# A change to a kernel

A Trainium2 kernel in raw Bass. Each change is traced through the code before it is run; then its result is given, and at the end why.

## The inputs

From the reference program:

~~~python
kernel_name = 'mk_flamingo_gated_d1_seqx_r4_d77ec5'
~~~

The reference program's inputs, by name, type and shape:

~~~text
x: float32 [4, 512, 512]
itok_BxS_13_99985: int32 [4, 512]
ctx_2048: float32 [4, 512, 512]
g_xattn: float32 [1]
g_ffn: float32 [1]
L0_ffn_w_gate: float32 [2048, 512]
L0_ffn_w_up: float32 [2048, 512]
L0_ffn_w_down: float32 [512, 2048]
~~~

## The kernel

This version passes the check below. Parts that the changes do not touch are left out, as marked.

~~~python
from contextlib import ExitStack
import concourse.bass as bass
from concourse import mybir
F32 = mybir.dt.float32
F32R = mybir.dt.float32r
BF16 = mybir.dt.bfloat16
I32 = mybir.dt.int32
I8 = mybir.dt.int8
ALU = mybir.AluOpType
ACT = mybir.ActivationFunctionType
AX_X = mybir.AxisListType.X
P = 128
T = 2048
D = 512
F = 2048
E = 4
NT = T // P
DC = D // P
# ... lines 19 to 22 left out
NI = NT + E - 1
# ... lines 24 to 26 left out
Q_EPS = 1e-5
QB = 128.0
MAGIC = 12582912.0
HAD_SCALE = float(F) ** -0.5
C_ID, C_H, C_TRI, C_ONE, C_IOTA = 0, P, 2 * P, 3 * P, 4 * P
C_TOK, C_ROW = 5 * P, 5 * P + NT
C_PART, C_N = 5 * P + 2 * NT, 5 * P + 2 * NT + 4
def ds(i, n=1):
    return bass.ds(i, n)
class Steps:
    def __init__(self, eng, sem, base=0):
        self.eng, self.sem, self.base, self.n = eng, sem, base, 0
    def did(self, ins):
        ins.then_inc(self.sem, 1)
        self.n += 1
        return self.n
    def wait(self, number=None):
        self.eng.wait_ge(self.sem, self.base + (self.n if number is None else number))
def gated_moe_bitnet_kernel(nc, x, ids, ctxt, wgate, wup, wdown, gates, consts, out):
    with ExitStack() as persistent:
        def sb(name, shape, dt, stack=persistent):
            return stack.enter_context(nc.sbuf_tensor(name, shape, dt))
        def sem(name):
            return persistent.enter_context(nc.semaphore(name))
        cst = sb("cst", [P, C_N], F32)
        ident = cst[:, C_ID:C_ID + P]
        had = cst[:, C_H:C_H + P]
        xs = sb("xs", [P, NT, D], F32)
        wq = sb("wq", [P, 3, DC * F], BF16)
        order = sb("order", [P, NT], I32)
        gate_in = sb("gate_in", [P, 2], F32)
        tanh_g = sb("tanh_g", [P, 2], F32)
        wabs = sb("wabs", [P, 4], F32)
        wsum = sb("wsum", [P, 3], F32)
        wmean = sb("wmean", [P, 3], F32)
        wscale = sb("wscale", [P, 3], F32)
        gate_c = sb("gate_c", [P, 1], F32)
        up_c = sb("up_c", [P, 1], F32)
        down_c = sb("down_c", [P, 1], F32)
        spacer = sb("spacer", [P, 1], F32)
        neg_half = sb("neg_half", [P, 1], F32)
        item_stats = sb("item_stats", [P, 2, 6], F32)
        item_mv = sb("item_mv", [P, 2, 2], F32)
        item_var = sb("item_var", [P, 2], F32)
        item_rstd = sb("item_rstd", [P, 2], F32)
        ffn_stats = sb("ffn_stats", [P, 2, 6], F32)
        ffn_mv = sb("ffn_mv", [P, 2, 2], F32)
        ffn_var = sb("ffn_var", [P, 2], F32)
# ... lines 75 to 80 stand in the diff
        xrec = sb("xrec", [P, 2], F32)
        xqs = sb("xqs", [P, 2], F32)
        gate_s = sb("gate_s", [P, 2], F32)
        up_s = sb("up_s", [P, NT], F32)
        early = ExitStack()
        stage = sb("stage", [P, 4, 4 * D], F32, early)
        ct_hi = sb("ct_hi", [P, E * DC, D], F32R, early)
        ct_lo = sb("ct_lo", [P, E * DC, D], F32R, early)
        scratch = sb("scratch", [P, 4, D], F32, early)
# ... lines 90 to 94 left out
        xT_hi = sb("xT_hi", [P, D], F32R, early)
        xT_lo = sb("xT_lo", [P, D], F32R, early)
        aT_hi = sb("aT_hi", [P, D], F32R, early)
        aT_lo = sb("aT_lo", [P, D], F32R, early)
        idt = sb("idt", [P, NT], I32, early)
        member = sb("member", [P, E, NT], F32, early)
        total = sb("total", [P, E * NT], F32, early)
        incl = sb("incl", [P, E * NT], F32, early)
        excl = sb("excl", [P, E * NT], F32, early)
# ... lines 104 to 127 left out
        late = ExitStack()
# ... lines 129 to 141 left out
        yamax = sb("yamax", [P, 2], F32, late)
        yrec = sb("yrec", [P, 2], F32, late)
        yqs = sb("yqs", [P, 2], F32, late)
        out_s = sb("out_s", [P, NT], F32, late)
        res = sb("res", [P, 2, D], F32, late)
        late.close()
        bank = [persistent.enter_context(nc.psum_tensor(f"bank{b}", [P, 512], F32)) for b in range(8)]
        ps_xT, ps_h, ps_aT, ps_y, ps_rank, ps_order, ps_wsum = (bank[b] for b in (0, 1, 2, 3, 4, 5, 6))
        ps_y_last = bank[4]
        ps_gate, ps_up, ps_mT, ps_had, ps_down = bank[0], (bank[1], bank[2]), (bank[3], bank[5]), bank[4], (bank[6], bank[7])
        end_had = (ps_had, ps_up[0])
        in_ids, in_small, in_gate = sem("in_ids"), sem("in_small"), sem("in_gate")
        in_slot = [sem(f"in_slot{c}") for c in range(4)]
        gathered = [sem(f"gathered{t}") for t in range(7)]
        dve_step, pool_step, act_step = sem("dve_step"), sem("pool_step"), sem("act_step")
        member_set, rank_done, picks_set, order_done, order_set = map(
            sem, ("member_set", "rank_done", "picks_set", "order_done", "order_set"))
        tables_set, tanh_done = sem("tables_set"), sem("tanh_done")
        ct_hi_set, ct_lo_set = sem("ct_hi_set"), sem("ct_lo_set")
        stats_set, rstd_set, xn_set = sem("stats_set"), sem("rstd_set"), sem("xn_set")
        xT_done, xT_hi_set, xT_lo_set = sem("xT_done"), sem("xT_hi_set"), sem("xT_lo_set")
        h_done, sil_set, act_set = sem("h_done"), sem("sil_set"), sem("act_set")
# ... lines 164 to 170 stand in the diff
        factor_c_set = sem("factor_c_set")
        pick_tile_set, row_picks_set = sem("pick_tile_set"), sem("row_picks_set")
        xrec_set, yamax_set, yrec_set = map(sem, ("xrec_set", "yamax_set", "yrec_set"))
        xqT_set = sem("xqT_set")
        gate_done, up_done, sg_set, prod_set = sem("gate_done"), sem("up_done"), sem("sg_set"), sem("prod_set")
        mixed_set, mT_done, mT_set = sem("mixed_set"), sem("mT_done"), sem("mT_set")
        had_done, y_set = sem("had_done"), sem("y_set")
        yqs_set, yround_set, yq_set, yq_end_set = map(
            sem, ("yqs_set", "yround_set", "yq_set", "yq_end_set"))
        down_done, res_set, sum_done = sem("down_done"), sem("res_set"), sem("sum_done")
        neg_had_set, yq_end_act = sem("neg_had_set"), sem("yq_end_act")
        yqT_set = [sem(f"yqT_set{m}") for m in range(NQ)]
        stored = [sem("stored0"), sem("stored1")]
        res_free = sem("res_free")
# ... lines 185 to 187 left out
        def _(sp):
            sp.dma_start(idt[:, :], ids).then_inc(in_ids, 16)
            sp.dma_start(cst[:, :], consts).then_inc(in_small, 16)
            sp.dma_start(gate_in[:, :], gates).then_inc(in_gate, 16)
            for e in range(E):
                sp.dma_start(stage[:, e, :], ctxt[:, e, :]).then_inc(in_slot[e], 16)
            for w in range(3):
                for c in range(4):
# ... lines 196 to 204 stand in the diff
                    sp.wait_ge(up_done, NQ * (t - 1))
                sp.dma_start_transpose(xqT[:, t % 2, :, :], xq[:, t % 2, :]).then_inc(xqT_set, 16)
            def turn_y(t, m):
                if t == NT - 2:
                    sp.wait_ge((yq_end_set, yq_end_act)[m // 2], m % 2 + 1)
                elif t == NT - 1:
                    sp.wait_ge((yq_end_set, yq_end_act)[m % 2], 2 + m // 2 + 1)
                else:
                    sp.wait_ge(yq_set, t * NQ + (m + 1))
                if t >= 1:
                    sp.wait_ge(down_done, (t - 1) * NQ + (m + 1))
                sp.dma_start_transpose(yqT[:, m, :, :], yq[:, t % 2, 512 * m:512 * (m + 1)]).then_inc(yqT_set[m], 16)
# ... lines 217 to 232 left out
        def _(pool):
# ... lines 234 to 238 left out
            def gather(t):
                pool.indirect_dma_start(out=xs[:, t, :], out_offset=None, in_=x,
                                        in_offset=bass.IndirectOffsetOnAxis(ap=order[:, t:t + 1], axis=0),
                                        bounds_check=T - 1).then_inc(gathered[min(t, 6)], 16)
            def item_scale(k, n):
                b = k % 2
                pool.wait_ge(stats_set, k + 1)
                nc.gpsimd.tensor_scalar(item_var[:, b:b + 1], item_mv[:, b, 1:2], 1.0, LN_EPS, ALU.mult,
                                        ALU.add).then_inc(pool_step, 1)
# ... lines 248 to 330 left out
        def _(pe):
            def f32_transposes(bank_, src, done):
                for c in range(4):
                    last = nc.tensor.transpose(bank_[:, c * P:(c + 1) * P], src(c), ident)
# ... lines 335 to 342 left out
            for half in range(2):
                pe.wait_ge(picks_set, 2 + half)
                for t in range(NT // 2 * half, NT // 2 * (half + 1)):
                    last = nc.tensor.matmul(ps_wsum[:, 0:2 * NT], pick_row[:, t, :],
# ... lines 347 to 356 left out
            def product(bank_, lhs_hi, lhs_lo, e, done):
                last = None
                for c in range(DC):
                    cols = slice(c * P, (c + 1) * P)
                    for n, (l, r) in enumerate(((lhs_hi, ct_hi), (lhs_hi, ct_lo), (lhs_lo, ct_hi))):
                        last = nc.tensor.matmul(bank_[:, :], l[:, cols], r[:, ds(e * DC + c), :],
                                                start=(c == 0 and n == 0), stop=(c == DC - 1 and n == 2))
                last.then_inc(done, 1)
            def x_transposes(k, b):
                pe.wait_ge(xn_set, k + 1)
                f32_transposes(ps_xT, lambda c: xn[:, b, c * P:(c + 1) * P], xT_done)
            def up_product(k, b, first=False):
                e = expert_of(k)
                pe.wait_ge(ct_hi_set, e + 1)
                pe.wait_ge(ct_lo_set, e + 1)
                pe.wait_ge(xT_hi_set, k + 1)
                pe.wait_ge(xT_lo_set, k + 1)
                if not first:
                    pe.wait_ge(act_set, k)
                product(ps_h, xT_hi[:, :], xT_lo[:, :], e, h_done)
            def a_transposes(k):
                pe.wait_ge(act_set, k + 1)
                f32_transposes(ps_aT, lambda c: act[:, c * P:(c + 1) * P], aT_done)
            def down_product(k, bank_=ps_y):
                e = expert_of(k)
                pe.wait_ge(aT_hi_set, k + 1)
                pe.wait_ge(aT_lo_set, k + 1)
                product(bank_, aT_hi[:, :], aT_lo[:, :], e, y_done)
            spin(24)
            pe.wait_ge(stats_set, 1)
            spin(5)
            x_transposes(0, 0)
            spin(6)
            pe.wait_ge(tables_set, 1)
            up_product(0, 0, first=True)
# ... lines 392 to 412 stand in the diff
                q = t * NQ + n
                if not (isinstance(q, int) and q == 0):
                    pe.wait_ge(sg_set, q)
                for c in range(DC):
                    last = nc.tensor.matmul(ps_gate[:, :], xqT[:, b, c, :],
                                            wq[:, 0, c * F + 512 * n:c * F + 512 * (n + 1)],
                                            start=(c == 0), stop=(c == DC - 1))
                last.then_inc(gate_done, 1)
                if not (isinstance(q, int) and q < 2):
                    pe.wait_ge(prod_set, q - 1)
                for c in range(DC):
                    last = nc.tensor.matmul(ps_up[n % 2][:, :], xqT[:, b, c, :],
                                            wq[:, 1, c * F + 512 * n:c * F + 512 * (n + 1)],
                                            start=(c == 0), stop=(c == DC - 1))
                last.then_inc(up_done, 1)
# ... lines 428 to 433 left out
            def hadamard(t, n, bank_):
                pe.wait_ge(mT_set, t * NQ + n + 1)
                for c in range(4):
                    last = nc.tensor.matmul(bank_[:, c * P:(c + 1) * P], mT[:, n % 2, c, :], had, start=True, stop=True)
                last.then_inc(had_done, 1)
            def down_product_int(t, b, m):
                pe.wait_ge(yqT_set[m], t * 16 + 16)
                for g in range(4):
                    block_ = (m + 2) % NQ * 4 + g
                    last = nc.tensor.matmul(ps_down[b][:, :], yqT[:, m, g, :], wq[:, 2, block_ * D:(block_ + 1) * D],
                                            start=(m == 0 and g == 0), stop=(m == 3 and g == 3))
                last.then_inc(down_done, 1)
            def body(t, b, gu=True, had_=True, down=True, down_last=True):
                for n in range(NQ):
                    y_quarter, t_down, b_down = (down, t - 3, 1 - b) if n == 3 else (down_last, t - 4, b)
                    m = (n - 3) % NQ
                    if had_:
# ... lines 451 to 457 stand in the diff
                        if not (isinstance(q, int) and q == 0):
                            pe.wait_ge(y_set, q)
                        hadamard(t - 2, n, ps_had)
                    if y_quarter:
                        if m == 0 and not (isinstance(t, int) and t < 5):
                            pe.wait_ge(res_set, t - 4)
                        down_product_int(t_down, b_down, m)
# ... lines 465 to 468 left out
            def last_hadamard(p):
# ... lines 470 to 474 left out
                for c in range(4):
                    nc.tensor.matmul(end_had[p % 2][:, c * P:(c + 1) * P], mT[:, upper, c, :], had, start=True, stop=False)
                    last = nc.tensor.matmul(end_had[p % 2][:, c * P:(c + 1) * P], mT[:, lower, c, :],
                                            had if p % 2 else neg_had[:, :], start=False, stop=True)
                last.then_inc(had_done, 1)
            def drain():
                Z, A, B, C = NT - 4, NT - 3, NT - 2, NT - 1
# ... lines 482 to 515 left out
                down_product_int(A, A % 2, 3)
                for t in (B, C):
                    pe.wait_ge(res_set, t - 1)
                    for m in range(NQ):
                        down_product_int(t, t % 2, m)
            pe.wait_ge(wq_set, 8)
            for t in range(4):
# ... lines 523 to 530 stand in the diff
                    body(t + b, b)
            for t in range(NT - 2, NT):
                body(t, t % 2)
            drain()
        @block.scalar
        def _(act_e):
            act_e.wait_ge(in_gate, 16)
            nc.scalar.activation(tanh_g[:, :], gate_in[:, :], ACT.Tanh).then_inc(tanh_done, 1)
            nc.scalar.activation(item_var[:, :], gate_in[:, :], ACT.Silu).then_inc(act_step, 1)
            for e in range(E):
                act_e.wait_ge(in_slot[e], 16)
                nc.scalar.activation(ct_hi[:, e * DC:(e + 1) * DC, :].rearrange("p c n -> p (c n)"), stage[:, e, :],
                                     ACT.Copy).then_inc(ct_hi_set, 1)
                if e == 0:
                    act_e.wait_ge(pick_tile_set, 1)
                    act_e.wait_ge(in_small, 16)
                    nc.scalar.activation(pick_part[:, :, 1, :], pick_tile[:, :, :], ACT.Copy,
                                         scale=cst[:, C_PART:C_PART + 1]).then_inc(row_picks_set, 1)
            def x_upper(k, b):
                act_e.wait_ge(xT_done, k + 1)
                nc.scalar.activation(xT_hi[:, :], ps_xT[:, :], ACT.Copy).then_inc(xT_hi_set, 1)
            def silu_h(k):
                act_e.wait_ge(h_done, k + 1)
                nc.scalar.activation(sil, ps_h[:, :], ACT.Silu).then_inc(sil_set, 1)
            def a_upper(k):
                act_e.wait_ge(aT_done, k + 1)
                nc.scalar.activation(aT_hi[:, :], ps_aT[:, :], ACT.Copy).then_inc(aT_hi_set, 1)
            def weight_abs(w, c):
                act_e.wait_ge(in_slot[c], w * 16 + 32)
# ... lines 560 to 605 stand in the diff
                    act_e.wait_ge(yq_set, q - 1)
                nc.scalar.activation(y8[:, m % 2, :], y[:, b, 512 * m:512 * (m + 1)], ACT.Copy,
                                     scale=yqs[:, b:b + 1]).then_inc(yround_set, 1)
            def y_widen(t, b, m):
                act_e.wait_ge(yround_set, t * NQ + m + 1)
                nc.scalar.activation(yq[:, b, 512 * m:512 * (m + 1)], y8[:, m % 2, :], ACT.Copy).then_inc(yq_set, 1)
            def mT_evacuate(t, n):
                q = t * NQ + n
                act_e.wait_ge(mT_done, q + 1)
                if not (isinstance(q, int) and q < 2):
                    act_e.wait_ge(had_done, q - 1)
                nc.scalar.activation(mT[:, n % 2, :, :].rearrange("p c m -> p (c m)"), ps_mT[n % 2][:, :],
                                     ACT.Copy).then_inc(mT_set, 1)
            def y_evacuate(t, b, n, bank_):
                act_e.wait_ge(had_done, t * NQ + n + 1)
                nc.scalar.activation(y[:, b, 512 * n:512 * (n + 1)], bank_[:, :], ACT.Copy).then_inc(y_set, 1)
            def body(t, b, gu=True, had_=True, rnd=True, rnd_last=True, xt=True):
                for n in range(NQ):
                    rounding, t_rnd, b_rnd = (rnd, t - 3, 1 - b) if n >= 1 else (rnd_last, t - 4, b)
                    m = (n - 1) % NQ
                    if had_:
                        mT_evacuate(t - 2, n)
                    if rounding and n != 1:
                        y_round(t_rnd, b_rnd, m)
                    if gu:
                        q = t * NQ + n
                        act_e.wait_ge(gate_done, q + 1)
                        if not (isinstance(q, int) and q < 2):
                            act_e.wait_ge(prod_set, q - 1)
                        if n == 0:
                            act_e.wait_ge(factors_set, t + 1)
                        nc.scalar.activation(sg[:, n % 2, :], ps_gate[:, :], ACT.Silu,
                                             scale=gate_s[:, b:b + 1]).then_inc(sg_set, 1)
                    if rounding and n == 1:
                        act_e.wait_ge(yqs_set, t_rnd + 1)
                        y_round(t_rnd, b_rnd, m)
                    if rounding:
                        y_widen(t_rnd, b_rnd, m)
                    if xt and n == 0:
                        ln_normalise(t + 1, 1 - b)
                    if xt and n == 2:
                        ln_round(t + 1, 1 - b)
                    if had_:
                        y_evacuate(t - 2, b, n, ps_had)
# ... lines 650 to 654 left out
            def end_integers(t, m, i):
# ... lines 656 to 660 left out
                else:
                    act_e.wait_ge(yq_end_act, i - 1)
                nc.scalar.activation(y8[:, i % 2, :], y[:, b, 512 * m:512 * (m + 1)], ACT.Copy,
                                     scale=yqs[:, b:b + 1]).then_inc(yround_set, 1)
                act_e.wait_ge(yround_set, (NT - 2) * NQ + i + 1)
                act_e.wait_ge(yqT_set[m], t * 16 - 16)
                nc.scalar.activation(yq[:, b, 512 * m:512 * (m + 1)], y8[:, i % 2, :],
                                     ACT.Copy).then_inc(yq_end_act, 1)
            def drain():
                Z, A, B, C = NT - 4, NT - 3, NT - 2, NT - 1
# ... lines 671 to 678 left out
                act_e.wait_ge(yqs_set, A + 1)
# ... lines 680 to 695 left out
                last_y(2)
                last_y(3)
                end_integers(C, 1, 2)
                end_integers(C, 3, 3)
            def last_y(p):
                n = LAST_ORDER[p]
                act_e.wait_ge(had_done, (NT - 1) * NQ + p + 1)
# ... lines 703 to 711 stand in the diff
                    body(t + b, b)
            for t in range(NT - 2, NT):
                body(t, t % 2, xt=t < NT - 1)
                if t == NT - 2:
                    nc.scalar.activation(neg_had[:, :], had, ACT.Copy, scale=-1.0).then_inc(neg_had_set, 1)
            drain()
        @block.vector
        def _(dve):
            tt, ts, stt = nc.vector.tensor_tensor, nc.vector.tensor_scalar, nc.vector.scalar_tensor_tensor
            st = Steps(dve, dve_step)
            dve.wait_ge(in_ids, 16)
            for e in range(1, E):
                st.did(ts(member[:, e, :], idt[:, :], float(PER_EXPERT * e), None, ALU.is_ge))
            st.did(nc.vector.memset(incl[:, :], 1.0))
            st.wait()
            st.did(ts(member[:, 0, :], member[:, 1, :], -1.0, 1.0, ALU.mult, ALU.add))
            for e in range(1, E - 1):
                last = tt(member[:, e, :], member[:, e, :], member[:, e + 1, :], ALU.subtract)
            last.then_inc(member_set, 1)
            def ct_lower(e):
                dve.wait_ge(ct_hi_set, e + 1)
                hi = ct_hi[:, e * DC:(e + 1) * DC, :].rearrange("p c n -> p (c n)")
                lo = ct_lo[:, e * DC:(e + 1) * DC, :].rearrange("p c n -> p (c n)")
                tt(lo, stage[:, e, :], hi.bitcast(F32), ALU.subtract).then_inc(ct_lo_set, 1)
# ... lines 736 to 739 left out
            st.wait()
            st.did(nc.vector.tensor_tensor_scan(excl[:, :], incl[:, :], total[:, :], 0.0, ALU.mult, ALU.add))
            st.wait()
            st.did(tt(excl[:, :], excl[:, :], total[:, :], ALU.subtract))
            st.wait()
            pl = place[:, :, :].rearrange("p e t -> p (e t)")
            st.did(tt(pl, ps_rank[:, 0:64], excl[:, :], ALU.add))
            st.wait()
            st.did(tt(pl, pl, member[:, :, :].rearrange("p e t -> p (e t)"), ALU.mult))
            st.wait()
            st.did(nc.vector.tensor_reduce(pos[:, :], place[:, :, :].rearrange("p e t -> p t e"), AX_X, ALU.add))
            st.wait()
# ... lines 752 to 761 left out
            def row_picks(half):
                own = slice(NT // 2 * half, NT // 2 * (half + 1))
# ... lines 764 to 808 left out
            L, X = N_LEAD, N_LEAD + E - 1
# ... lines 810 to 820 left out
            def tile_of(k):
                if isinstance(k, int) and k < N_LEAD:
                    return k
                return dve.value_load(tile_tab[0:1, ds(k)], min_val=0, max_val=NT - 1)
            def rows(tau):
                return xs[:, ds(tau), :].rearrange("p a n -> p (a n)")
            def stats(k, b, s, tau=None):
                tau = tile_of(k) if tau is None else tau
                s.did(nc.vector.bn_stats(item_stats[:, b, :], rows(tau)))
                s.wait()
                nc.vector.memset(spacer[:, :], 0.0)
                nc.vector.bn_aggr(item_mv[:, b, :], item_stats[:, b, :]).then_inc(stats_set, 1)
            def normalise(k, b, tau=None):
                tau = tile_of(k) if tau is None else tau
                dve.wait_ge(rstd_set, k + 1)
                dve.wait_ge(stats_set, k + 1)
                ts(xn[:, b, :], rows(tau), item_mv[:, b, 0:1], item_rstd[:, b:b + 1], ALU.subtract,
                   ALU.mult).then_inc(xn_set, 1)
            def x_lower(k, b):
                dve.wait_ge(xT_hi_set, k + 1)
                tt(xT_lo[:, :], ps_xT[:, :], xT_hi[:, :].bitcast(F32), ALU.subtract).then_inc(xT_lo_set, 1)
            def act_mul(k):
                dve.wait_ge(sil_set, k + 1)
                tt(act, ps_h[:, :], sil, ALU.mult).then_inc(act_set, 1)
            def a_lower(k):
                dve.wait_ge(aT_hi_set, k + 1)
                tt(aT_lo[:, :], ps_aT[:, :], aT_hi[:, :].bitcast(F32), ALU.subtract).then_inc(aT_lo_set, 1)
            def update(k, bank_=ps_y, tau=None):
                tau = tile_of(k) if tau is None else tau
                dve.wait_ge(y_done, k + 1)
                stt(rows(tau), bank_[:, :], weight[:, ds(k)], rows(tau), ALU.mult, ALU.add).then_inc(item_done, 1)
            ct_lower(0)
            dve.wait_ge(gathered[0], 16)
            stats(0, 0, st)
            dve.wait_ge(gathered[1], 16)
# ... lines 856 to 864 left out
            dve.wait_ge(gathered[2], 16)
            stats(2, 0, st)
            a_lower(0)
            normalise(2, 0)
            def ln_stats(t, b, s):
                s.did(nc.vector.bn_stats(ffn_stats[:, b, :], rows(t)))
            def ln_aggregate(t, b, s):
                s.wait()
                nc.vector.memset(spacer[:, :], 0.0)
                nc.vector.bn_aggr(ffn_mv[:, b, :], ffn_stats[:, b, :]).then_inc(fstats_set, 1)
            def ln_max(t, b, s):
                dve.wait_ge(xn2_set, t + 1)
                return s.did(nc.vector.tensor_reduce(xmax[:, b:b + 1], xn2[:, b, :], AX_X, ALU.max,
                                                     apply_absolute_value=True))
            def ln_clip(b, s, max_step):
                s.wait(max_step)
                ts(xamax[:, b:b + 1], xmax[:, b:b + 1], Q_EPS, None, ALU.max).then_inc(xamax_set, 1)
            def ln_reciprocal(t, b):
                dve.wait_ge(xamax_set, t + 1)
                nc.vector.reciprocal(xrec[:, b:b + 1], xamax[:, b:b + 1]).then_inc(xrec_set, 1)
            def ln_quantise(t, b):
                dve.wait_ge(xround_set, t + 1)
# ... lines 887 to 953 stand in the diff
                return s.did(nc.vector.tensor_reduce(ymax_part[:, b, part:part + 1], y[:, b, 512 * first:512 * end],
                                                     AX_X, ALU.max, apply_absolute_value=True))
            def y_max_all(b, s, part_step, parts=2):
                s.wait(part_step)
                return s.did(nc.vector.tensor_reduce(ymax[:, b:b + 1], ymax_part[:, b, 0:parts], AX_X, ALU.max))
            def y_clip(t, b, s, max_step):
                dve.wait_ge(factors_set, t + 1)
                s.wait(max_step)
                ts(yamax[:, b:b + 1], ymax[:, b:b + 1], up_s[:, ds(t)], Q_EPS, ALU.mult, ALU.max).then_inc(yamax_set, 1)
            def y_reciprocal(t, b):
                dve.wait_ge(yamax_set, t + 1)
                nc.vector.reciprocal(yrec[:, b:b + 1], yamax[:, b:b + 1]).then_inc(yrec_set, 1)
            def multiply(t, b, n):
                dve.wait_ge(sg_set, t * NQ + (n + 1))
                dve.wait_ge(up_done, t * NQ + (n + 1))
                tt(prod[:, b, 4 * n:4 * n + 4, :].rearrange("p c m -> p (c m)"), ps_up[n % 2][:, :],
                   sg[:, n % 2, :], ALU.mult).then_inc(prod_set, 1)
# ... lines 971 to 981 left out
            def finish(t, b):
                dve.wait_ge(down_done, t * NQ + NQ)
                dve.wait_ge(res_free, t + 1)
                stt(res[:, b, :], ps_down[b][:, :], out_s[:, ds(t)], rows(t), ALU.mult, ALU.add).then_inc(res_set, 1)
            def body(t, b, s, gu=True, bf=True, ym=True, rnd=True, fin=True, ln=True, ln2=True):
                o = 1 - b
                for n in range(NQ):
# ... lines 989 to 994 left out
                    if bf:
                        if n == 0:
                            dve.wait_ge(prod_set, (t - 1) * NQ + NQ)
                        else:
                            s.wait(bfly_step)
                        if n == 2 and not (isinstance(t, int) and t < 3):
# ... lines 1001 to 1003 left out
                    if rnd and n == 0 and not gu:
                        y_step = y_max(t - 3, o, 1, (2, 4), s)
                    if rnd and n == 1:
# ... lines 1007 to 1013 left out
                            bfly_step = s.did(butterfly(o, n, 1))
                    if rnd and n == 0:
                        y_step = y_max_all(o, s, y_step)
                    if ln and n == 1:
                        max_step = ln_max(t + 1, o, s)
                    if ln2 and n == 3:
                        ln_stats(t + 2, b, s)
# ... lines 1021 to 1032 stand in the diff
                        ln_aggregate(t + 2, b, s)
                    if rnd and n == 0:
                        y_clip(t - 3, o, s, y_step)
            def y_integers(t, b, m):
                quarter = y[:, b, 512 * m:512 * (m + 1)]
                st.did(ts(quarter, quarter, yqs[:, b:b + 1], MAGIC, ALU.mult, ALU.add))
                st.wait()
                dve.wait_ge(yqT_set[m], t * 16 - 16)
                ts(yq[:, b, 512 * m:512 * (m + 1)], quarter, MAGIC, QB - 1, ALU.subtract,
                   ALU.min).then_inc(yq_end_set, 1)
            def end_scales(t, step, parts):
                b = t % 2
                step = y_max_all(b, st, step, parts)
                y_clip(t, b, st, step)
                y_reciprocal(t, b)
                dve.wait_ge(yrec_set, t + 1)
                ts(yqs[:, b:b + 1], yrec[:, b:b + 1], up_s[:, t:t + 1], QB, ALU.mult, ALU.mult).then_inc(yqs_set, 1)
                st.did(ts(out_s[:, t:t + 1], yamax[:, b:b + 1], down_c[:, :], None, ALU.mult))
            def drain():
                Z, A, B, C = NT - 4, NT - 3, NT - 2, NT - 1
# ... lines 1053 to 1055 left out
                step = y_max(A, A % 2, 1, (2, 4), st)
                level = st.did(butterfly(c, 0, 1))
                end_scales(A, step, 2)
                for n in (1, 2):
                    st.wait(level)
# ... lines 1061 to 1063 left out
                    last = butterfly(c, n, 1)
                    if n == 1:
                        level = st.did(last)
                    else:
                        last.then_inc(mixed_set, 1)
                y_max(B, B % 2, 0, (0, 2), st)
                step = y_max(B, B % 2, 1, (2, 4), st)
                end_scales(B, step, 2)
# ... lines 1072 to 1075 left out
                for p in range(NQ):
# ... lines 1077 to 1080 left out
                    step = st.did(nc.vector.tensor_reduce(ymax_part[:, c, p:p + 1], y[:, c, 512 * n:512 * (n + 1)],
                                                          AX_X, ALU.max, apply_absolute_value=True))
                end_scales(C, step, NQ)
                dve.wait_ge(yqs_set, C + 1)
                for m in (0, 2):
                    y_integers(C, c, m)
                finish(B, B % 2)
# ... lines 1088 to 1098 stand in the diff
            base, per = st.n, st.n - before
            with dve.Fori(2, NT // 2 - 1) as pair:
                for b in range(2):
                    t = pair * 2
                    s = Steps(dve, dve_step, (t + (b - 4)) * per + base)
                    body(t + b, b, s)
                    assert s.n == per, s.n
            st.n += (NT - 6) * per
            for t in range(NT - 2, NT):
                body(t, t % 2, st, **flags(t))
            drain()
def constants():
# ... lines 1111 to 1118 left out
    c[:, C_ONE:C_ONE + P] = 1.0
# ... lines 1120 to 1151 left out
~~~

## The check

Each version is built for the chip and then run in the instruction-level simulator with its race detector on. The run must end, and the outputs must be finite and agree with the reference within bounds. A version can fail by a data race, a semaphore race, a deadlock, NaN or inf, wrong values, a read of memory that it has not written, or a refusal by the build. The simulator fills memory that was never written with NaN and refuses most reads of bytes that still belong to an earlier tile.

## Change 1, to the kernel above

~~~diff
--- before.py
+++ after.py
@@ -75,6 +75,7 @@
         ffn_rstd = sb("ffn_rstd", [P, 2], F32)
         ffn_shift = sb("ffn_shift", [P, 2], F32)
         xn2 = sb("xn2", [P, 2, D], F32)
+        w8 = xn2[:, :, :].bitcast(I8)
         xq = sb("xq", [P, 2, D], BF16)
         xmax = sb("xmax", [P, 2], F32)
         xamax = sb("xamax", [P, 2], F32)
@@ -164,7 +165,7 @@
         aT_done, aT_hi_set, aT_lo_set = sem("aT_done"), sem("aT_hi_set"), sem("aT_lo_set")
         y_done, item_done = sem("y_done"), sem("item_done")
         wabs_set, wsum_done = sem("wabs_set"), sem("wsum_done")
-        wclip_set, wq_set = sem("wclip_set"), sem("wq_set")
+        wscale_set, wround_set, wq_set = sem("wscale_set"), sem("wround_set"), sem("wq_set")
         fstats_set, frstd_set, xq_set = sem("fstats_set"), sem("frstd_set"), sem("xq_set")
         xamax_set, factors_set, xn2_set, xqs_set, xround_set = map(
             sem, ("xamax_set", "factors_set", "xn2_set", "xqs_set", "xround_set"))
@@ -196,9 +197,9 @@
                     if w == 0:
                         sp.wait_ge(ct_lo_set, c + 1)
                     else:
-                        sp.wait_ge(wq_set, 4 * (w - 1) + c + 1)
+                        sp.wait_ge(wround_set, 4 * (w - 1) + c + 1)
                     sp.dma_start(stage[:, c, :], W_DRAM[w][:, c, :]).then_inc(in_slot[c], 16)
-            sp.wait_ge(wq_set, 9)
+            sp.wait_ge(wround_set, 9)
             def turn_x(t):
                 sp.wait_ge(xq_set, t + 1)
                 if t >= 2:
@@ -392,21 +393,16 @@
             x_transposes(1, 1)
             spin(14)
             a_transposes(0)
-            def round_(w, last=False):
-                for i in range(6):
-                    k = w * 6 + (i + 1)
-                    up_product(k, (i + 1) % 2)
-                    if not (last and i == 5):
-                        x_transposes(k + 1, i % 2)
-                    down_product(k - 1)
-                    a_transposes(k)
-                    if i == 2:
-                        pe.wait_ge(wabs_set, w * 4 + 4)
-                        nc.tensor.matmul(ps_wsum[:, 0:4], cst[:, C_ONE:C_ONE + P],
-                                         wabs[:, :], start=True, stop=True).then_inc(wsum_done, 1)
-            with pe.Fori(0, 2) as w:
-                round_(w)
-            round_(2, last=True)
+            for k in range(1, NI):
+                up_product(k, k % 2)
+                if k + 1 < NI:
+                    x_transposes(k + 1, 1 - k % 2)
+                down_product(k - 1)
+                a_transposes(k)
+                if k % 5 == 3 and k // 5 < 3:
+                    pe.wait_ge(wabs_set, k // 5 * 4 + 4)
+                    nc.tensor.matmul(ps_wsum[:, 0:4], cst[:, C_ONE:C_ONE + P],
+                                     wabs[:, :], start=True, stop=True).then_inc(wsum_done, 1)
             def gate_up(t, b, n):
                 if n == 0:
                     pe.wait_ge(xqT_set, t * 16 + 16)
@@ -451,7 +447,7 @@
                         mix_transposes(t - 2, b, n)
                     if gu:
                         if isinstance(t, int) and t == 0 and n == 1:
-                            pe.wait_ge(aT_lo_set, NI)
+                            down_product(NI - 1, ps_y_last)
                         gate_up(t, b, n)
                     if had_:
                         q = (t - 2) * NQ + n
@@ -523,8 +519,6 @@
                 if t == 3:
                     pe.wait_ge(wq_set, 12)
                 body(t, t % 2, had_=t >= 2, down=t >= 3, down_last=False)
-                if t == 0:
-                    down_product(NI - 1, ps_y_last)
             with pe.Fori(2, NT // 2 - 1) as pair:
                 for b in range(2):
                     t = pair * 2
@@ -560,46 +554,50 @@
                 nc.scalar.activation(wq[:, 2, c * F:(c + 1) * F], stage[:, c, :], ACT.Abs,
                                      accum_out=wabs[:, c:c + 1]).then_inc(wabs_set, 1)
             def weight_round(w, c):
-                act_e.wait_ge(wclip_set, w * 4 + (c + 1))
-                act_e.wait_ge(ct_hi_set, E)
-                nc.scalar.activation(wq[:, ds(w), c * F:(c + 1) * F].rearrange("p a n -> p (a n)"),
-                                     stage[:, c, :], ACT.Copy, bias=-MAGIC).then_inc(wq_set, 1)
+                j = 4 * w + c
+                act_e.wait_ge(wscale_set, w + 1)
+                if j >= 2:
+                    act_e.wait_ge(wq_set, j - 1)
+                nc.scalar.activation(w8[:, j % 2, :], stage[:, c, :], ACT.Copy,
+                                     scale=wscale[:, w:w + 1]).then_inc(wround_set, 1)
             x_upper(0, 0)
             silu_h(0)
             x_upper(1, 1)
             a_upper(0)
             def ln_normalise(t, b):
                 act_e.wait_ge(frstd_set, t + 1)
-                act_e.wait_ge(ct_hi_set, E)
+                if isinstance(t, int) and t < 2:
+                    act_e.wait_ge(wq_set, 11 + t)
                 nc.scalar.activation(xn2[:, b, :], xs[:, ds(t), :].rearrange("p a n -> p (a n)"), ACT.Identity,
                                      scale=ffn_rstd[:, b:b + 1], bias=ffn_shift[:, b:b + 1]).then_inc(xn2_set, 1)
             def ln_round(t, b):
                 act_e.wait_ge(xqs_set, t + 1)
                 nc.scalar.activation(xn2[:, b, :], xn2[:, b, :], ACT.Copy, bias=MAGIC,
                                      scale=xqs[:, b:b + 1]).then_inc(xround_set, 1)
-            def round_(w, last=False):
-                for i in range(6):
-                    k = w * 6 + (i + 1)
-                    if last and i == 5:
-                        ln_round(0, 0)
-                    silu_h(k)
-                    if not (last and i == 5):
-                        x_upper(k + 1, i % 2)
-                    if i == 0 and w >= 1:
-                        weight_round(w - 1, 3)
-                    if 1 <= i <= 2:
-                        weight_abs(w, 2 * i - 1)
-                    if 3 <= i <= 4:
-                        weight_round(w, i - 3)
-                    a_upper(k)
-                    if i < 2:
-                        weight_abs(w, 2 * i)
-                    if last and i == 4:
-                        ln_normalise(0, 0)
-                    if i == 5:
-                        weight_round(w, 2)
-            for w in range(3):
-                round_(w, last=w == 2)
+            for k in range(1, NI):
+                w, i = k // 5, k % 5
+                silu_h(k)
+                if k + 1 < NI:
+                    x_upper(k + 1, 1 - k % 2)
+                if w < 3 and i in (2, 3):
+                    weight_abs(w, 2 * i - 3)
+                if w < 3 and i == 4:
+                    weight_round(w, 0)
+                if w >= 1 and i == 0:
+                    weight_round(w - 1, 2)
+                if k == NI - 2:
+                    ln_round(0, 0)
+                a_upper(k)
+                if w < 3 and i in (1, 2):
+                    weight_abs(w, 2 * i - 2)
+                if w < 3 and i == 4:
+                    weight_round(w, 1)
+                if w >= 1 and i == 0:
+                    weight_round(w - 1, 3)
+                if k >= NI - 3 and k < NI - 1:
+                    ln_normalise(k - (NI - 3), k - (NI - 3))
+                if k == NI - 1:
+                    ln_round(1, 1)
             def y_round(t, b, m):
                 q = t * NQ + m
                 if not (isinstance(q, int) and q < 2):
@@ -703,9 +701,7 @@
                 nc.scalar.activation(y[:, (NT - 1) % 2, 512 * n:512 * (n + 1)], end_had[p % 2][:, :],
                                      ACT.Copy).then_inc(y_set, 1)
             for t in range(4):
-                body(t, t % 2, had_=t >= 2, rnd=t >= 3, rnd_last=False)
-                if t == 0:
-                    weight_round(2, 3)
+                body(t, t % 2, had_=t >= 2, rnd=t >= 3, rnd_last=False, xt=t >= 1)
             with act_e.Fori(2, NT // 2 - 1) as pair:
                 for b in range(2):
                     t = pair * 2
@@ -887,67 +883,76 @@
                 if not (isinstance(t, int) and t < 2):
                     dve.wait_ge(xqT_set, t * 16 - 16)
                 ts(xq[:, b, :], xn2[:, b, :], MAGIC, QB - 1, ALU.subtract, ALU.min).then_inc(xq_set, 1)
-            def round_(w, s, last=False):
-                for i in range(6):
-                    k = w * 6 + (i + 1)
-                    b = (i + 1) % 2
-                    c = i - 2
-                    more = not (last and i >= 4)
-                    if more:
-                        tau_next = tile_of(k + 2)
-                    tau_update = tile_of(k - 1)
-                    act_mul(k)
-                    if last and i == 5:
-                        ln_quantise(0, 0)
-                        a_lower(k)
-                    else:
-                        x_lower(k + 1, 1 - b)
-                    if w == 0 and i < 3:
-                        dve.wait_ge(gathered[i + 3], 16)
-                    if w == 0 and i == 3:
-                        dve.wait_ge(gathered[6], 16 * (NT - 6))
-                    if i > 0:
-                        dve.wait_ge(item_done, k - 1)
-                    if last and i == 4:
-                        ln_stats(0, 0, s)
-                        ln_aggregate(0, 0, s)
-                    if more:
-                        stats(k + 2, b, s, tau_next)
-                    update(k - 1, tau=tau_update)
-                    if more:
-                        dve.wait_ge(item_done, k)
-                        normalise(k + 2, b, tau_next)
-                    if not (last and i == 5):
-                        a_lower(k)
-                    if last and i == 3:
-                        s.did(ts(gate_c[:, :], wmean[:, 0:1], 1.0 / QB, None, ALU.mult))
-                        s.did(ts(up_c[:, :], wmean[:, 1:2], HAD_SCALE / QB, None, ALU.mult))
-                        ts(down_c[:, :], wmean[:, 2:3], tanh_g[:, 1:2], 1.0 / QB, ALU.mult,
-                           ALU.mult).then_inc(factor_c_set, 1)
-                    if last and i == 4:
-                        step = ln_max(0, 0, s)
-                        ln_clip(0, s, step)
-                        ln_reciprocal(0, 0)
-                        dve.wait_ge(xrec_set, 1)
-                        ts(xqs[:, 0:1], xrec[:, 0:1], QB, 1.0, ALU.mult, ALU.mult).then_inc(xqs_set, 1)
-                        ln_stats(1, 1, s)
-                        ln_aggregate(1, 1, s)
-                    if i == 2:
-                        dve.wait_ge(wsum_done, w + 1)
-                        s.did(nc.vector.tensor_reduce(wsum[:, ds(w)], ps_wsum[:, 0:4], AX_X, ALU.add))
-                        s.wait()
-                        s.did(ts(wmean[:, ds(w)], wsum[:, ds(w)], 1.0 / (D * F), Q_EPS, ALU.mult, ALU.max))
-                        s.wait()
-                        s.did(nc.vector.reciprocal(wscale[:, ds(w)], wmean[:, ds(w)]))
-                        s.wait()
-                    if i >= 2:
-                        s.did(ts(stage[:, c, :], stage[:, c, :], wscale[:, ds(w)], 1.0, ALU.mult, ALU.min))
-                        s.wait()
-                        ts(stage[:, c, :], stage[:, c, :], -1.0, MAGIC, ALU.max, ALU.add).then_inc(wclip_set, 1)
-                dve.wait_ge(item_done, w * 6 + 6)
-            for w in range(3):
-                round_(w, st, last=w == 2)
-            dve.wait_ge(wq_set, 11)
+            def weight_scale(w):
+                own = slice(w, w + 1)
+                dve.wait_ge(wsum_done, w + 1)
+                st.did(nc.vector.tensor_reduce(wsum[:, own], ps_wsum[:, 0:4], AX_X, ALU.add))
+                st.wait()
+                st.did(ts(wmean[:, own], wsum[:, own], 1.0 / (D * F), Q_EPS, ALU.mult, ALU.max))
+                st.wait()
+                nc.vector.reciprocal(wscale[:, own], wmean[:, own]).then_inc(wscale_set, 1)
+            def weight_clip(w, c):
+                j = 4 * w + c
+                dve.wait_ge(wround_set, j + 1)
+                ts(wq[:, w, c * F:(c + 1) * F], w8[:, j % 2, :], 1.0, -1.0, ALU.min, ALU.max).then_inc(wq_set, 1)
+            def ln_scale_first(t, b):
+                step = ln_max(t, b, st)
+                ln_clip(b, st, step)
+                ln_reciprocal(t, b)
+            for k in range(1, NI):
+                b, w, i = k % 2, k // 5, k % 5
+                more = k + 2 < NI
+                if more:
+                    tau_next = tile_of(k + 2)
+                tau_update = tile_of(k - 1)
+                act_mul(k)
+                if k + 1 < NI:
+                    x_lower(k + 1, 1 - b)
+                if k <= 3:
+                    dve.wait_ge(gathered[k + 2], 16)
+                if k == 4:
+                    dve.wait_ge(gathered[6], 16 * (NT - 6))
+                if k == NI - 2:
+                    ln_scale_first(0, 0)
+                    dve.wait_ge(xrec_set, 1)
+                    ts(xqs[:, 0:1], xrec[:, 0:1], QB, 1.0, ALU.mult, ALU.mult).then_inc(xqs_set, 1)
+                if k > 1:
+                    dve.wait_ge(item_done, k - 1)
+                if more:
+                    stats(k + 2, b, st, tau_next)
+                if k == NI - 1:
+                    ln_scale_first(1, 1)
+                    a_lower(k)
+                update(k - 1, tau=tau_update)
+                if more:
+                    dve.wait_ge(item_done, k)
+                    normalise(k + 2, b, tau_next)
+                if k >= NI - 3 and k < NI - 1:
+                    dve.wait_ge(item_done, k)
+                    ln_stats(k - (NI - 3), k - (NI - 3), st)
+                    ln_aggregate(k - (NI - 3), k - (NI - 3), st)
+                if k < NI - 1:
+                    a_lower(k)
+                if k >= NI - 2:
+                    ln_quantise(k - (NI - 2), k - (NI - 2))
+                if i == 3 and w < 3:
+                    weight_scale(w)
+                if i == 4 and w < 3:
+                    weight_clip(w, 0)
+                if i == 4 and w == 2:
+                    st.did(ts(gate_c[:, :], wmean[:, 0:1], 1.0 / QB, None, ALU.mult))
+                    st.did(ts(up_c[:, :], wmean[:, 1:2], HAD_SCALE / QB, None, ALU.mult))
+                    ts(down_c[:, :], wmean[:, 2:3], tanh_g[:, 1:2], 1.0 / QB, ALU.mult,
+                       ALU.mult).then_inc(factor_c_set, 1)
+                if i == 0 and w >= 1:
+                    weight_clip(w - 1, 1)
+                    weight_clip(w - 1, 2)
+                if i == 1 and 1 <= w < 3:
+                    weight_clip(w - 1, 3)
+                if k == NI - 2:
+                    weight_clip(2, 3)
+            dve.wait_ge(item_done, NI - 1)
+            dve.wait_ge(wround_set, 12)
             def y_max(t, b, part, quarters, s):
                 first, end = quarters
                 dve.wait_ge(y_set, t * NQ + end)
@@ -1021,12 +1026,9 @@
                     if ym and n == 2:
                         y_max(t - 2, b, 0, (0, 2), s)
                     if gu:
-                        late = isinstance(t, int) and t == 1
-                        if late and n == 1:
+                        multiply(t, b, n)
+                        if isinstance(t, int) and t == 0 and n == 1:
                             update(NI - 1, ps_y_last)
-                            multiply(t, b, 0)
-                        if not (late and n == 0):
-                            multiply(t, b, n)
                     if ln and n == 1:
                         ln_clip(o, s, max_step)
                     if ln2 and n == 3:
@@ -1088,11 +1090,9 @@
                 finish(C, c)
             def flags(t):
                 return dict(gu=t < NT, bf=1 <= t <= NT, ym=2 <= t < NT, rnd=3 <= t, fin=4 <= t,
-                            ln=t < NT - 1, ln2=t < NT - 2)
+                            ln=1 <= t < NT - 1, ln2=t < NT - 2)
             for t in range(4):
                 before = st.n
-                if t == 1:
-                    dve.wait_ge(wq_set, 12)
                 body(t, t % 2, st, **flags(t))
                 if t == 1:
                     dve.wait_ge(item_done, NI)
~~~

### Trace

1. The hunks in order.
- `w8 = xn2[...].bitcast(I8)`: a byte view of xn2, two slots.
- Semaphores: `wclip_set` goes, `wscale_set` and `wround_set` arrive.
- SP: stage reloads and the xqT guard wait on `wround_set`.
- PE: `Fori` and `round_` become a flat loop k=1..18. Wsum runs at k=3, 8, 13. `down_product(18, ps_y_last)` moves to body 0, n=1.
- ACT: `weight_round` writes w8 from stage. LN of tile 1 moves into the loop, where tile 0's already was, and body 0 gets `xt=False`.
- DVE: clipping becomes `weight_clip`, w8 to wq. LN scale and quantise of tiles 0 and 1 run in the loop, and the last update moves to body 0, n=1.
- `flags`: `ln` starts at t=1, and the t=1 wait on `wq_set` goes.

2. Shapes. xn2 is [P,2,512] F32, so each slot holds 2048 bytes and w8 is [P,2,2048]. `w8[:, j % 2, :]` matches `stage[:, c, :]` and `wq[:, w, c*F:(c+1)*F]`. Parity j%2 occupies exactly `xn2[:, j%2, :]`. ACT writes int8 in SBUF with a [P,1] scale. DVE reads int8 and writes bf16, and the engine converts its streams. Support of `bitcast` to a narrower type is not printed; that is a small residual risk.

3. Values. The old order was scale, clamp to ±1, then round by MAGIC. The new order is scale, convert to int8, then clamp. With nearest rounding the two agree while |w/mean| stays in int8 range. The existing y8 path also rounds through an ACT Copy with a scale, so this mechanism supplies the integers.

4. Is a w8 slot overwritten too soon? `weight_round` waits `wq_set, j - 1` for j>=2, which is the completed clip of j-2. Run it: k=4 rounds j=0 before `a_upper` and j=1 after it; DVE clips j=0 at the end of k=4. k=5 rounds j=2 (`wq_set` 1), then j=3 after `a_upper(5)` (`wq_set` 2). DVE clips j=1 and 2 after `a_lower(5)`, which needs only `a_upper(5)`. Clip j=3 follows at k=6. Middle: j=4 and 5 at k=9 wait for 3 and 4, already reached. Last: j=8 and 9 at k=14, j=10 and 11 at k=15. Round j=11 waits for 10, met by the clip of j=9 at the end of DVE k=15, whose `wround_set` 10 came at k=14. No cycle.

5. Stage and wabs. The reload of slot c waits for `wround_set` 4(w-1)+c+1, ACT's last read of it. `weight_abs(1,0)` at k=6 waits for `in_slot[0]` 48. That reload followed round j=0, `wscale_set` 1 and `wsum_done` 1, so PE had finished reading wabs. Abs calls fill `wabs_set` to 4, 8, 12 at k=3, 8, 13, before `a_upper`. PE's wsum waits are therefore met, and `weight_scale` follows on DVE. The Abs scratch output in wq[:,2] precedes clip j=8 through wabs, wsum and wscale.

6. wscale. `weight_scale` waits between the reduce, the wmean write and the reciprocal. ACT waits `wscale_set, w + 1`. At k=14 the constants read wmean, completed at k=13. `factor_c_set` comes before tile 0's `xamax_set`, and the `s.wait(max_step)` ahead of that one covers the two preceding `st.did` writes too.

7. xn2 against w8. `ln_normalise(0,0)` on ACT at k=16 waits for `wq_set` 11, the clip of j=10 at DVE k=15. `ln_normalise(1,1)` at k=17 waits for 12, the clip of j=11 at the end of DVE k=17. Does DVE k=17 wait on that normalise? It waits for `xn2_set` 1 (ACT k=16) and `xround_set` 1. ACT performs `ln_round(0,0)` before `a_upper(17)`, after `xqs_set` 1, which DVE gives before `a_lower(17)`. That closes without a cycle. `xn2_set` 2 is needed only at DVE k=18.

8. k=18. DVE does `act_mul(18)`, `ln_scale_first(1,1)`, `a_lower(18)`, `update(17)`, `ln_quantise(1,1)`. ACT does `silu_h(18)`, `a_upper(18)`, `ln_round(1,1)`. The last needs `xqs_set` 2. No printed line produces it for tile 1. The old flow had DVE supply only tile 0, with tile 1 served by steady-state code, whose producer (Pool or DVE) is left out. If it sat in the DVE body, now under `ln=False`, k=18 would hang. That DVE computed tile 0 explicitly and still relied on another place afterwards fits a Pool producer, fed by `xrec_set`, which `ln_reciprocal(1,1)` still raises. The Pool order is unseen. `fstats_set` 1 at k=16 follows `stats(18)`, so item 18 still precedes it; `xamax_set` 1 still precedes `fstats_set` 2, and `xamax_set` 2 still precedes `fstats_set` 3.

9. Bank 3. `down_product(k-1)` may not overtake `update(k-2)`. It waits for `aT_lo_set` k, from `a_lower(k-1)`, placed after `update(k-2)` and a wait `item_done, k-1` (by `more`, or the LN branch at k=17). At k=18 `a_lower` precedes `update(17)`, but product 18 goes to bank 4, so bank 3 stays safe.

10. Body 0 banks. Gate in bank 0: PE has waited for `xT_hi_set` and `xT_lo_set` 19. Up in bank 1: `act_set` 19 was waited on in `a_transposes(18)`. Bank 2 at n=1 was guarded by the removed `aT_lo_set, NI`; `down_product(18)` now waits for both aT semaphores at 19 ahead of `gate_up`. DVE's `multiply(0,1)` precedes `update(18)`, and PE needs nothing from that update. Bank 4 is next written at t=2, where gate_up's `prod_set` 7 lies beyond the update.

11. Early against late memory. Before, prod[0] and sg were already written while the last product read ct and aT. prod[1] now follows `update(18)` as well. SP's `wround_set` 9 retains the stage slot 0 guard for xqT. DVE's `wround_set` 12 replaces 11 then 12. xqT(0) starts one item earlier, which would matter only if it lay outside stage; the late layout is left out, and the guard on slot 0 points inside it.

12. Counts and tile data. Updates 0..17 give `item_done` 18 = NI-1, and the last gives 19. `wq_set` reaches 12. LN of tiles 0 and 1 at k=16 and 17 follows `item_done` 16 and 17. `ln_normalise(2)` overwrites xn2[0] only after `frstd_set` 3, whose stats follow `ln_quantise(0)`. The measured `per` comes from t=3, where flags are unchanged.

13. Weighing. No certain fault appears. The riskiest new access is xn2 shared with w8, closed by `act_e.wait_ge(wq_set, 11 + t)` and `wq_set, j - 1`. The remaining risks are the unseen producer of `xqs_set` 2 and the late layout. The forecast is a pass.

Verdict before the run: it passes the check (chance of passing: 83 in 100).

### Result

The version failed with a semaphore race.

~~~text
SemaphoreRace: SP (I-87) increments semaphore 159:xqT_set from 16 to 32 and is not ordered after PE (I-3514)'s wait for it >= 16, which can be met by SP (I-85) (incremented it to 16) and also by this update: on hardware the wait may pass after either.
~~~

## Trying a fix

The message names PE's wait for `xqT_set` >= 16, SP (I-85), which raised it to 16, and SP (I-87), which raised it from 16 to 32: `gate_up(0, ...)`, `turn_x(0)` and `turn_x(1)`. `turn_x(1)` waits only for `xq_set` 2, because its `up_done` wait starts at `t >= 2`. The change set the race off by moving `ln_quantise(1, 1)` to k=18, where nothing depends on PE's first gate product. Two DMAs from one queue issuer need not complete in issue order, so counts from the second can stand in for missing counts of the first. A repair can order the second increment after PE's wait or after the first transpose's completion. SP waiting for `xqT_set` 16 supplies the latter and keeps tile 1's early quantisation. From tile 2 on, `up_done` serves.

~~~diff
--- before.py
+++ after.py
@@ -203,4 +203,6 @@
             def turn_x(t):
                 sp.wait_ge(xq_set, t + 1)
+                if t == 1:
+                    sp.wait_ge(xqT_set, 16)
                 if t >= 2:
                     sp.wait_ge(up_done, NQ * (t - 1))
~~~

The second transpose is now issued only after all 16 counts of the first, so its increment follows those that PE's wait counts. SP issued the first transpose before this wait, so no cycle arises. `turn_x(2)` still needs `xq_set` 3, which DVE gives in body 1 after `multiply(1, 1)`, hence after PE's wait for 32. The message shows `xqT_set` reaching 32, so tile 1's unseen scale producer did run. A later fault in left-out Pool or layout lines remains possible. Chance of passing: 82 in 100.

The patched version passed the check.

The pass confirms the missing order and bears out the forecast. The wait cures the fault; it gives up the overlap of tile 0's and tile 1's transposes, and the patched version was not run on a chip. A semaphore for each `xqT` slot would also serve. "From tile 2 on, `up_done` serves" is false: `NQ * (t - 1)` reaches only body t-2; the order behind PE's wait comes through `xq_set`, as the forecast says.

## Why change 1 failed

An increment that a wait did not count, but that can fill its count, is safe only behind that wait or behind the increments it counted. In the passing kernel, ACT's body 0 waited for `gate_done` 1 before `ln_normalise(1, ...)`, so tile 1's quantised row came after PE's wait.

A chip can be harmed (not run). The Trainium skill's DMA page says up to 16 engines each post +1, so with two DMAs in flight on one semaphore, early completions of the second can fill the first's count. PE could then read a partly landed `xqT` slot 0.

The trace in hindsight. Step 8 followed `ln_quantise(1,1)` only as a question of deadlock and never carried its `xq_set` increment to SP. Step 11 looked at `turn_x(0)` alone: "xqT(0) starts one item earlier". No step visited `turn_x(1)`.

It was assumed that moving tile 1's work ahead of body 0 mattered only for buffers and cycles. The removed ordering was printed: ACT's body waits for `gate_done` before `if xt and n == 0`, and body 0 now gets `xt=False`. Asking what held tile 1's increment back once that wait was gone would have exposed the gap.

Step 13's "No certain fault appears" is therefore false. Step 8's open point, the producer of `xqs_set` 2, did not become the reported failure.

To carry over. When a producer is moved ahead of the loop that consumes its data, list the waits it used to pass there, and check that each later increment of a shared semaphore still comes after the consumer's wait for the earlier count, or after the increments which that wait counts.
